# A change to a kernel

A Trainium2 kernel in raw Bass. Each change is traced through the code before it is run; then its result is given, and at the end why.

## The inputs

From the reference program:

~~~python
kernel_name = 'mk_vit_tower_d1_tok_img1024_r4_9b05f6'
~~~

The reference program's inputs, by name, type and shape:

~~~text
x: float32 [32, 3, 96, 96]
L0_tok_W: float32 [256, 768]
L0_tok_b: float32 [256]
L0_tok_cls_token: float32 [1, 1, 256]
L0_tok_pos_embedding: float32 [1, 37, 256]
L0_attn_Wq: float32 [256, 256]
L0_attn_bq: float32 [256]
L0_attn_Wk: float32 [256, 256]
L0_attn_bk: float32 [256]
L0_attn_Wv: float32 [256, 256]
L0_attn_bv: float32 [256]
L0_attn_Wo: float32 [256, 256]
L0_attn_bo: float32 [256]
L0_attn_gamma: float32 [256]
L0_attn_beta: float32 [256]
L0_ffn_switch_w: float32 [256, 8]
L0_ffn_switch_b: float32 [8]
L0_ffn_w1: float32 [8, 256, 1024]
L0_ffn_b1: float32 [8, 1024]
L0_ffn_w2: float32 [8, 1024, 256]
L0_ffn_b2: float32 [8, 256]
~~~

## The kernel

This version passes the check below. Parts that the changes do not touch are left out, as marked.

~~~python
import numpy as np
import concourse.bass as bass
from concourse import mybir
from contextlib import ExitStack
IMAGES, EMBED, PATCH, SIDE, CHANNELS = 32, 256, 16, 96, 3
GRID = SIDE // PATCH
TOKENS = GRID * GRID + 1
PIXELS = CHANNELS * PATCH * PATCH
PER = 3
GROUPS = -(-IMAGES // PER)
T = PER * TOKENS
ROWS = IMAGES * TOKENS
HEADS, HEAD = 16, 16
EXPERTS, HIDDEN = 8, 1024
P = 128
KP, KE, KH = PIXELS // P, EMBED // P, HIDDEN // P
STRIP, STRIPS = 32, 4
BLOCKS = (ROWS + (STRIP - 1) * EXPERTS) // STRIP
QUADS = -(-BLOCKS // STRIPS)
REGION = ROWS
# ... lines 21 to 26 stand in the diff
THRESH = 1
TABLE = {}
def _columns():
    at = 0
    for name, n in (("even", 1), ("odd", 1), ("trash_out", 1), ("descending", EXPERTS),
                    ("first_slot", EXPERTS), ("valid", GROUPS), ("trash_slot", GROUPS), ("token", GROUPS),
                    ("block", BLOCKS), ("block_row", BLOCKS), ("region_row", EXPERTS),
                    ("threshold", EXPERTS * THRESH), ("upto", EXPERTS * EXPERTS), ("expert", EXPERTS)):
# ... lines 35 to 38 left out
def vit_layer(nc, patches, w_embed, position, first_row, w_qk, b_qk, w_v, w_o, rows4, w_switch, b_switch,
              b1, b2, experts, table, identity, masks, no_ids, out):
    f32, bf16, i32 = mybir.dt.float32, mybir.dt.bfloat16, mybir.dt.int32
    ALU, ACT, AX = mybir.AluOpType, mybir.ActivationFunctionType, mybir.AxisListType
    SCALE = float(HEAD) ** -0.5
    ds = bass.ds
    ctx = ExitStack()
    with ctx:
        def sb(name, cols, dt=f32, parts=P):
            return ctx.enter_context(nc.sbuf_tensor(name, [parts, cols], dt))
        def sem(name):
            return ctx.enter_context(nc.semaphore(name))
        MASK_COLS = 4 * T + T + P + T
        ARENA = 6 * KE * HIDDEN + RING * PAY + 4 * HIDDEN + KE * P + 3 * EMBED
        W = sb("expert_weights", EXPERTS * 2 * KE * HIDDEN)
# ... lines 54 to 64 left out
        source_rows = sb("source_rows", QUADS, i32)
        live = sb("live", QUADS)
        arena = sb("arena", ARENA)
        class Places:
            def __init__(self):
                self.at = 0
            def take(self, cols):
                self.at += cols
                assert self.at <= ARENA, self.at
                return arena[:, self.at - cols:self.at]
        tokens_phase, experts_phase = Places(), Places()
        w1_strip = [None] + [experts_phase.take(KE * HIDDEN) for _ in range(STRIPS - 1)]
        w2_strip = [None] + [experts_phase.take(KE * HIDDEN) for _ in range(STRIPS - 1)]
        gathered_rows = [experts_phase.take(PAY) for _ in range(RING)]
# ... lines 79 to 87 left out
        first_row_sb = tokens_phase.take(EMBED)
        attention_weights = tokens_phase.take(KE * HIDDEN)
# ... lines 90 to 94 left out
        rows4_sb = tokens_phase.take(4 * EMBED)
        bv, bo, gamma, beta = (rows4_sb[0:T, i * EMBED:(i + 1) * EMBED] for i in range(4))
        w_switch_sb = sb("w_switch_sb", KE * EXPERTS)
        b_switch_sb = sb("b_switch_sb", EXPERTS)
        masks_sb = tokens_phase.take(MASK_COLS // 2).bitcast(bf16)
        causal, earlier = masks_sb[0:T, 0:4 * T], masks_sb[0:T, 4 * T:5 * T]
        ones_b, ident_b = masks_sb[0:T, 5 * T:5 * T + P], masks_sb[0:T, 5 * T + P:6 * T + P]
        token_rows = tokens_phase.take(KE * HIDDEN)
        hidden, attn, attn_g = (token_rows[:, i * EMBED:j * EMBED] for i, j in (
            (0, IN_FLIGHT), (IN_FLIGHT, IN_FLIGHT + 1), (IN_FLIGHT + 1, IN_FLIGHT + 2)))
        normed = tokens_phase.take(EMBED)
        normedT = tokens_phase.take(KE * T)
        qT = tokens_phase.take(KE * T)
        kT = tokens_phase.take(2 * KE * T)
        values = [tokens_phase.take(VALUES) for _ in range(2)]
        big = tokens_phase.take(2 * HEADS * T)
        probs, probsT = big[:, 0:HEADS * T], big[:, HEADS * T:2 * HEADS * T]
        sums = sb("sums", HEADS)
        inverse = sb("inverse", HEADS)
# ... lines 114 to 120 stand in the diff
        var_eps = sb("var_eps", 3)
        rstd = sb("rstd", 3)
        exponent = sb("exponent", 3)
        top = sb("top", HEADS)
        best = sb("best", 4)
        negated = sb("negated", EXPERTS)
        numer = sb("numer", EXPERTS)
        picks = sb("picks", EXPERTS)
        onehot = sb("onehot", EXPERTS, bf16)
        rank = sb("rank", EXPERTS)
# ... lines 131 to 139 stand in the diff
        scratch = hidden_rows
        b1_turned = payload[1][0:EXPERTS * KH, 0:P]
        of_experts = sb("of_experts", 5 * EXPERTS)
        needs_i = sb("needs_i", 2 * EXPERTS, i32)
        of_quads = sb("of_quads", 4 * QUADS)
# ... lines 145 to 155 left out
        p_b1 = bank[7][0:EXPERTS * KH, 0:P]
        def col(name, parts=P, at=None):
            a, b = TABLE[name]
            if at is None:
                return tab[0:parts, a:b]
            return tab[0:parts, ds(a + at, 1)]
        EMBED_PIECES = 3
        w_embed_loaded = [sem(f"w_embed_loaded_{i}") for i in range(EMBED_PIECES)]
        embed_loaded, qk_loaded, attn_loaded, ffn_loaded = (
            sem("embed_loaded"), sem("qk_loaded"), sem("attn_loaded"), sem("ffn_loaded"))
        second_patches_loaded = sem("second_patches_loaded")
        patches_loaded, embedded, hidden_made = sem("patches_loaded"), sem("embedded"), sem("hidden_made")
        dve_ready = sem("dve_ready")
        a_stats, a_moments = sem("a_stats"), sem("a_moments")
        rstd_made, normed_made = sem("rstd_made"), sem("normed_made")
        var_eps_made = sem("var_eps_made")
        normed_turned, normedT_made = sem("normed_turned"), sem("normedT_made")
        k_made, v_made, k_copied, v_copied = sem("k_made"), sem("v_made"), sem("k_copied"), sem("v_copied")
        scored, top_found, probs_made = sem("scored"), sem("top_found"), sem("probs_made")
        probs_turned, probsT_made = sem("probs_turned"), sem("probsT_made")
        inverted, inverse_made, inverse_turned, inverseT_made, weighed, weightedT_made = (
            sem("inverted"), sem("inverse_made"), sem("inverse_turned"), sem("inverseT_made"),
            sem("weighed"), sem("weightedT_made"))
        projected, attn_made, c_stats, c_moments, attn_g_made = (
            sem("projected"), sem("attn_made"), sem("c_stats"), sem("c_moments"), sem("attn_g_made"))
        beta_added, residual_made, d_stats, d_moments = (
            sem("beta_added"), sem("residual_made"), sem("d_stats"), sem("d_moments"))
        normed2_made, normed2_turned, normed2T_made = (
# ... lines 184 to 194 stand in the diff
        w1_copied = [None] + [sem(f"w1_copied_{s}") for s in range(1, STRIPS - 1)]
        w1_loaded = [sem(f"w1_loaded_{half}") for half in range(2)]
        w2_copied = [None] + [sem(f"w2_copied_{s}") for s in range(1, STRIPS)]
        ffn_out, ffn_read, target_diff, target_made, result_made = (
            sem("ffn_out"), sem("ffn_read"), sem("target_diff"), sem("target_made"), sem("result_made"))
        b1_loaded, b2_loaded = ([sem(f"{name}_{i}") for i in range(n)] for name, n in (("b1_loaded", 2), ("b2_loaded", RING)))
        b1_turn, b1_copied, b1_written = sem("b1_turn"), sem("b1_copied"), sem("b1_written")
        constants_made = sem("constants_made")
# ... lines 203 to 210 stand in the diff
        WEIGHT_LOADS = 16
        ROUTE_STEPS = 6
        SOURCE_READY, TABLE_READY = 15, 19
        START_PRODUCTS, WAIT_PRODUCTS, FETCH_PRODUCTS = 8, 6, 17
        LAST = GROUPS + 4
        FULL = GROUPS
        def hidden_of(g):
            return hidden[0:T, ds(g % IN_FLIGHT * EMBED, EMBED)]
# ... lines 219 to 221 left out
        def runs(t, stage):
            return not isinstance(t, int) or 0 <= t - stage < GROUPS
        def later(g, n=1):
            return not isinstance(g, int) or g >= n
        def steps(eng, step, finish):
            for t in range(FULL):
                step(t, t % 2)
            step(GROUPS, GROUPS % 2)
            finish()
        G = GROUPS - 1
        assert (GROUPS - FULL) % 2 == 0 and G % 2 == 0
        def up_to(count):
            return min(count, GROUPS) if isinstance(count, int) else count
        def turns(q, ring):
            return 16 * (q // ring) + 16
# ... lines 237 to 242 left out
        def w1_of(e):
            return W[:, ds(e * KE * HIDDEN, KE * HIDDEN)]
        def w2_of(e):
            return W[:, ds(W2_AT + e * KE * HIDDEN, KE * HIDDEN)]
        def expert(eng, strip, q):
            at = strip * QUADS + q
            return eng.value_load(expert_in[0:1, at:at + 1], min_val=0, max_val=EXPERTS - 1)
        block = ctx.enter_context(nc.Block(no_gpsimd_drain=True))
        @block.sync
        def _(sp):
            sp.dma_start(patch_sb, patches[0, :, :]).then_inc(patches_loaded, 16)
            for i in range(EMBED_PIECES):
                piece = slice(i * KP * EMBED // EMBED_PIECES, (i + 1) * KP * EMBED // EMBED_PIECES)
                sp.dma_start(w_embed_sb[:, piece], w_embed[:, piece]).then_inc(w_embed_loaded[i], 16)
            sp.dma_start(position_sb[0:T, :], position).then_inc(embed_loaded, 16)
            sp.dma_start(first_row_sb[0:T, :], first_row).then_inc(embed_loaded, 16)
            sp.dma_start(ident[:, :], identity).then_inc(embed_loaded, 16)
            sp.dma_start(second_patches, patches[1, :, :]).then_inc(second_patches_loaded, 16)
            for dst, src in ((w_qk_sb, w_qk), (b_qk_sb, b_qk), (tab, table)):
                sp.dma_start(dst[:, :], src).then_inc(qk_loaded, 16)
            sp.dma_start(big[0:T, 0:masks_sb.shape[1]], masks).then_inc(qk_loaded, 16)
# ... lines 264 to 270 stand in the diff
                    .then_inc(patches_loaded, 16)
            each = W.shape[1] // WEIGHT_LOADS
# ... lines 273 to 288 stand in the diff
                if t >= spread:
                    load_weights(early + t - spread)
                elif t >= 1:
                    for n in range(early * (t - 1) // (spread - 1), early * t // (spread - 1)):
                        load_weights(n)
# ... lines 294 to 310 stand in the diff
                    if q:
                        sp.wait_ge(ffn_hidden, halves(q - 1, half))
                    sp.dma_start(w1_half(w1_strip[3], half),
# ... lines 314 to 321 stand in the diff
        def _(pool):
            def settled():
                pool.sem_inc(pool_passed)
            def inverse_deviations(t):
                for stage, moments_sem in ((0, a_moments), (3, c_moments), (4, d_moments)):
                    if runs(t, stage):
                        pool.wait_ge(moments_sem, t - stage + 1)
                        settled()
                for stage, used_sem in ((1, normed_made), (4, residual_made), (5, normed2_made)):
                    if runs(t, stage):
                        pool.wait_ge(used_sem, t - stage + 1)
                        settled()
                variance = moments[0:T, :].rearrange("p (i c) -> p i c", c=2)[:, :, 1]
                nc.gpsimd.tensor_scalar(var_eps[0:T, :], variance, EPS, None, ALU.add).then_inc(var_eps_made, 1)
                pool.wait_ge(var_eps_made, t + 1)
                settled()
                nc.gpsimd.tensor_tensor(rstd[0:T, :], var_eps[0:T, :], exponent[0:T, :], ALU.pow).then_inc(rstd_made, 1)
            def add_beta(g):
                pool.wait_ge(normed_made, g + 1)
# ... lines 341 to 411 stand in the diff
                    pool.wait_ge(hidden_read, halves(q - 2, 1))
                    settled()
                nc.gpsimd.indirect_dma_start(b1_rows[q % 2], None, b1_dram[:, :],
                                             bass.IndirectOffsetOnAxis(expert_of[:, q:q + 1], 0)) \
                    .then_inc(b1_loaded[q % 2], 16)
            def fetch_b2(q):
                pool.wait_ge(x_turned, q + 1)
                settled()
                nc.gpsimd.indirect_dma_start(gathered_rows[q % RING][:, EMBED:2 * EMBED], None, b2_table,
                                             bass.IndirectOffsetOnAxis(expert_of[:, q:q + 1], 0)) \
                    .then_inc(b2_loaded[q % RING], 16)
            def store(q):
                if q:
                    pool.wait_ge(stored, 16 * q)
                    settled()
                pool.wait_ge(target_made, q + 1)
                settled()
                pool.wait_ge(result_made, q + 1)
# ... lines 430 to 457 stand in the diff
                    fetch_b2(q + 1)
            store(QUADS - 2)
            store(QUADS - 1)
            pool.wait_ge(stored, 16 * QUADS)
        @block.scalar
        def _(act):
            def copy_q_and_k(g):
                act.wait_ge(k_made, g + 1)
                if later(g):
                    act.wait_ge(scored, 2 * g)
                for c in range(KE):
# ... lines 469 to 471 left out
                    for parity, name in enumerate(("even", "odd")):
                        to = (2 * c + parity) * T
                        ins = nc.scalar.activation(kT[:, to:to + T], p_k[:, at], ACT.Identity,
                                                   bias=k_bias[:, KE * parity + c:KE * parity + c + 1],
                                                   scale=col(name))
                ins.then_inc(k_copied, 1)
            def copy_probsT(g):
                if later(g):
# ... lines 480 to 515 left out
            def route_numer(g):
# ... lines 517 to 519 left out
                nc.scalar.activation(numer[0:T, :], negated[0:T, :], ACT.Exp, bias=best[0:T, 0:1], scale=-1.0,
                                     accum_out=best[0:T, 2:3]).then_inc(numer_made, 1)
# ... lines 522 to 547 left out
                route_numer(G)
            steps(act, step, finish)
# ... lines 550 to 557 stand in the diff
                nc.scalar.activation(w1_half(w1_strip[2], half), w1_half(w1_of(e), half), ACT.Copy) \
                    .then_inc(w1_copied[2], 1)
# ... lines 560 to 581 left out
            for q in range(QUADS):
# ... lines 583 to 597 left out
        def _(pe):
            mm, turn = nc.tensor.matmul, nc.tensor.transpose
            def keep_clock(products, tile=ident):
                for _ in range(products):
                    mm(bank[6][:, 0:P], tile[:, 0:P], tile[:, 0:P], start=True, stop=True)
            def embed(g):
# ... lines 604 to 606 left out
                else:
                    pe.wait_ge(patches_loaded, 16 * g if later(g) else 16)
# ... lines 609 to 673 left out
            def weigh(g, place):
                pe.wait_ge(v_copied, g + 1)
                if later(g):
# ... lines 677 to 689 left out
            def project_out(g):
                pe.wait_ge(weightedT_made, g + 1)
                for k in range(KE):
# ... lines 693 to 705 stand in the diff
                pe.wait_ge(normed2T_made, g + 1)
                for k in range(KE):
                    ins = mm(route_banks[other][1], n2T_places[other][:, k * T:(k + 1) * T],
                             w_switch_sb[:, k * EXPERTS:(k + 1) * EXPERTS],
                             start=(k == 0), stop=(k == KE - 1))
                ins.then_inc(logits_made, 1)
            def count(g, other=0):
                pe.wait_ge(route_steps, ROUTE_STEPS * g + 5)
                mm(route_banks[other][2], earlier, onehot[0:T, :], start=True, stop=True)
                mm(route_banks[other][3], ones_b, onehot[0:T, :], start=True, stop=True).then_inc(ranked, 1)
            def step(t, place):
# ... lines 717 to 739 left out
                if early:
                    keep_clock(WAIT_PRODUCTS)
# ... lines 742 to 748 stand in the diff
                    turn_normed(t)
                    turn(p_b1, b1_sb[:, :], ident[:, :]).then_inc(b1_turn, 1)
# ... lines 751 to 754 left out
            def finish():
                count(G - 3)
# ... lines 757 to 769 stand in the diff
            pe.wait_ge(dve_ready, 1)
            keep_clock(START_PRODUCTS, values[0])
# ... lines 772 to 779 stand in the diff
            def turn_rows(q):
                pe.wait_ge(gathered[q % RING], turns(q, RING))
                if q:
                    pe.wait_ge(xT_made, q)
                rows = gathered_rows[q % RING]
# ... lines 785 to 787 left out
            def first_layer(e, q):
                pe.wait_ge(xT_made, q + 1)
                for half in range(2):
# ... lines 791 to 795 left out
                    for k in range(KE):
                        at = k * HIDDEN + half * HIDDEN // 2
                        for strip in range(STRIPS):
                            if strip == 0:
                                w1 = W[:, ds(e * KE * HIDDEN + at, HIDDEN // 2)]
# ... lines 801 to 849 left out
        def _(dve):
            v = nc.vector
            def settled():
                dve.sem_inc(dve_passed)
            def mean(i):
                return moments[0:T, 2 * i:2 * i + 1]
            def row_stats(i, rows, made, g, stats_sem):
                dve.wait_ge(made, g + 1)
                settled()
                v.bn_stats(stats[0:T, 6 * i:6 * i + 6], rows).then_inc(stats_sem, 1)
            def row_moments(i, g, stats_sem, moments_sem):
                dve.wait_ge(stats_sem, g + 1)
                settled()
                v.bn_aggr(moments[0:T, 2 * i:2 * i + 2], stats[0:T, 6 * i:6 * i + 6]).then_inc(moments_sem, 1)
            def embed_rows(g):
                dve.wait_ge(embedded, g + 1)
                if later(g, IN_FLIGHT):
                    dve.wait_ge(payload_copied, 2 * (g - IN_FLIGHT) + 2)
                v.tensor_tensor(hidden_of(g), p_h, position_sb[0:T, :], ALU.add) \
                    .then_inc(hidden_made, 1)
            def inverse_deviations(t):
                if runs(t, 3):
                    scale_attention(t - 3)
                if runs(t, 2) and t <= GROUPS:
                    widen_inverse(t - 2)
                dve.wait_ge(rstd_made, t + 1)
            def normalize(g):
                if later(g):
# ... lines 878 to 887 stand in the diff
                dve.wait_ge(attn_g_made, g + 1)
                h = hidden_of(g)
                v.scalar_tensor_tensor(h, attn_g[0:T, :], rstd[0:T, 1:2], h, ALU.mult, ALU.add) \
                    .then_inc(residual_made, 1)
            def find_top(g, half):
                if half == 0 and later(g):
# ... lines 894 to 899 left out
            def copy_values(g, place):
                dve.wait_ge(v_made, g + 1)
                v.tensor_tensor(values[place][0:T, :].rearrange("p (h d) -> p h d", h=HEADS)[:, :, 0:HEAD],
                                p_v.rearrange("p (h d) -> p h d", h=HEADS),
                                bv.rearrange("p (h d) -> p h d", h=HEADS), ALU.add).then_inc(v_copied, 1)
            def invert(g):
                dve.wait_ge(probs_made, 4 * g + 4)
                if later(g):
                    dve.wait_ge(inverse_made, g)
                v.reciprocal(inverse[0:T, :], sums[0:T, :]).then_inc(inverted, 1)
            def widen_inverse(g):
                dve.wait_ge(inverted, g + 1)
                if later(g):
# ... lines 913 to 915 left out
            def divide(g):
                dve.wait_ge(inverseT_made, g + 1)
                if later(g):
                    dve.wait_ge(projected, g)
                v.tensor_tensor(weightedT[:, :], p_oT, inverseT[:, :], ALU.mult).then_inc(weightedT_made, 1)
            def attention_rows(g):
                dve.wait_ge(projected, g + 1)
                v.tensor_tensor(attn[0:T, :], p_y, bo, ALU.add).then_inc(attn_made, 1)
            def scale_attention(g):
                dve.wait_ge(c_moments, g + 1)
                v.scalar_tensor_tensor(attn_g[0:T, :], attn[0:T, :], mean(1), gamma, ALU.subtract, ALU.mult) \
                    .then_inc(attn_g_made, 1)
            def pick(g, other=0):
                n = ROUTE_STEPS * g
                dve.wait_ge(logits_made, g + 1)
                if later(g):
                    dve.wait_ge(numer_made, g)
                v.scalar_tensor_tensor(negated[0:T, :], route_banks[other][1], -1.0, b_switch_sb[0:T, :],
                                       ALU.mult, ALU.subtract).then_inc(route_steps, 1)
                dve.wait_ge(route_steps, n + 1)
                v.tensor_reduce(best[0:T, 0:1], negated[0:T, :], AX.X, ALU.min).then_inc(route_steps, 1)
                dve.wait_ge(route_steps, n + 2)
                v.scalar_tensor_tensor(picks[0:T, :], negated[0:T, :], best[0:T, 0:1], col("descending", T),
                                       ALU.is_equal, ALU.mult).then_inc(route_steps, 1)
                dve.wait_ge(route_steps, n + 3)
                v.tensor_reduce(best[0:T, 1:2], picks[0:T, :], AX.X, ALU.max).then_inc(route_steps, 1)
                dve.wait_ge(route_steps, n + 4)
                if later(g):
# ... lines 944 to 952 stand in the diff
                    dve.wait_ge(own_rank, 4 * g)
                v.tensor_tensor(rank[0:T, :], route_banks[other][2], next_slot[0:T, :], ALU.add) \
                    .then_inc(own_rank, 1)
# ... lines 956 to 975 stand in the diff
            def d_row_moments(g):
                row_stats(2, hidden_of(g), residual_made, g, d_stats)
                row_moments(2, g, d_stats, d_moments)
            def step(t, place):
                if runs(t, 0):
# ... lines 981 to 991 stand in the diff
                    v.tensor_copy(masks_sb[0:T, :], big[0:T, 0:masks_sb.shape[1]]).then_inc(dve_ready, 1)
                    v.tensor_scalar(q_bias[:, :], b_qk_sb[:, 0:KE], SCALE, None, ALU.mult).then_inc(dve_ready, 1)
                    for parity, name in enumerate(("even", "odd")):
                        v.tensor_scalar(k_bias[:, KE * parity:KE * (parity + 1)], b_qk_sb[:, KE:2 * KE],
                                        col(name), None, ALU.mult).then_inc(dve_ready, 1)
                inverse_deviations(t)
# ... lines 998 to 1004 stand in the diff
                    copy_values(t - 1, place)
# ... lines 1006 to 1027 left out
            def place_constants():
                v.tensor_scalar(strip_i[:, :], col("trash_out"), -float(ROWS), None, ALU.add) \
                    .then_inc(constants_made, 1)
                dve.wait_ge(constants_made, 1)
                v.tensor_scalar(strip_i[:, :], strip_i[:, :], 5, None, ALU.logical_shift_right) \
                    .then_inc(constants_made, 1)
                dve.wait_ge(constants_made, 2)
                v.tensor_copy(strip_f[:, :], strip_i[:, :]).then_inc(constants_made, 1)
                dve.wait_ge(constants_made, 3)
                v.tensor_scalar(block_of[:, :], col("block").rearrange("p (q s) -> p q s", s=STRIPS)[:, :, 0],
# ... lines 1038 to 1044 stand in the diff
            v.memset(values[1][:, :], 0.0).then_inc(dve_ready, 1)
            dve.wait_ge(dve_ready, 2)
            dve.wait_ge(embed_loaded, 16 * EMBED_LOADS)
            v.tensor_tensor(position_sb[0:T, :], position_sb[0:T, :], first_row_sb[0:T, :], ALU.add) \
# ... lines 1049 to 1083 stand in the diff
                n[0] += 1
                ins.then_inc(tables_steps, 1)
# ... lines 1086 to 1094 left out
            E, Q, B = EXPERTS, QUADS, BLOCKS
# ... lines 1096 to 1104 left out
            dve.wait_ge(own_rank, 4 * GROUPS)
            dve.wait_ge(constants_made, 5)
            link(v.tensor_scalar(padded, next_slot[:, :], float(STRIP - 1), None, ALU.add))
            link(v.tensor_scalar(shifted, padded, 5, None, ALU.logical_shift_right))
            link(v.scalar_tensor_tensor(needs, col("first_slot"), -1.0 / STRIP, shifted, ALU.mult, ALU.add))
# ... lines 1110 to 1147 left out
            def add_b1(q, half):
                if half == 0:
                    dve.wait_ge(b1_loaded[q % 2], turns(q, 2))
# ... lines 1151 to 1154 left out
                v.tensor_tensor(hidden_rows[:, at], p_hidden[half][:, :], b1_rows[q % 2][:, at], ALU.add) \
                    .then_inc(hidden_read, 1)
            def aim(q):
                dve.wait_ge(gathered[q % RING], turns(q, RING))
# ... lines 1159 to 1162 left out
                v.scalar_tensor_tensor(target_f[:, :], gathered_rows[q % RING][:, PAY - 1:PAY], col("trash_out"),
                                       live[:, q:q + 1], ALU.subtract, ALU.mult).then_inc(target_diff, 1)
                dve.wait_ge(target_diff, q + 1)
                v.tensor_tensor(target[:, q % 2:q % 2 + 1], target_f[:, :], col("trash_out"), ALU.add) \
                    .then_inc(target_made, 1)
            def combine(q):
                r = q % RING
                rows = gathered_rows[r]
                dve.wait_ge(ffn_out, halves(q, 1))
                dve.wait_ge(b2_loaded[r], turns(q, RING))
                if q:
                    dve.wait_ge(result_made, q)
                v.tensor_tensor(ffn_sum, p_ffn[q % 2][:, 0:EMBED], rows[:, EMBED:2 * EMBED], ALU.add) \
                    .then_inc(ffn_read, 1)
                dve.wait_ge(ffn_read, q + 1)
# ... lines 1178 to 1185 stand in the diff
            copy_w1(e1, 0, 1)
            copy_w2(e1, e3, 0, 0)
            copy_w2(e1, e3, 0, 1)
            for q in range(QUADS):
# ... lines 1190 to 1194 left out
                if q + 1 < QUADS:
# ... lines 1196 to 1198 left out
                if q + 1 < QUADS:
# ... lines 1200 to 1203 left out
            copy_w2(before1, before3, QUADS - 1, 1)
            combine(QUADS - 2)
            aim(QUADS - 1)
            combine(QUADS - 1)
def _constants():
# ... lines 1209 to 1220 left out
    token = T * np.arange(GROUPS)[None, :] + row[:, None]
# ... lines 1222 to 1233 left out
    return tab, np.eye(P, dtype=np.float32), masks
# ... lines 1235 to 1276 left out
~~~

## The check

Each version is built for the chip and then run in the instruction-level simulator with its race detector on. The run must end, and the outputs must be finite and agree with the reference within bounds. A version can fail by a data race, a semaphore race, a deadlock, NaN or inf, wrong values, a read of memory that it has not written, or a refusal by the build. The simulator fills memory that was never written with NaN and refuses most reads of bytes that still belong to an earlier tile. The race detector takes semaphore waits and drains, with what follows from them, as order. Queue order serves between TensorE's matmuls and transposes, except in the row-tile case below; on another engine it does not order a compute instruction's write after an earlier compute instruction's read, whatever the distance. It also counts as data races, when nothing orders them, two engines on one PSUM bank and 32-partition quadrant, reads included; two matmuls from different row tiles of one tiling mode into one bank and quadrant; and two Pool instructions in which different Q7 cores both read or both write the same 16 partitions, the cores being counted from each operand's start partition. A wait on an engine's compute instruction covers its earlier compute instructions. Most reads of SBUF or PSUM bytes last written under another tensor's name are refused, padding included.

## Change 1, to the kernel above

~~~diff
--- before.py
+++ after.py
@@ -21,6 +21,7 @@
 PAY = 2 * EMBED + 2
 RING = 4
 IN_FLIGHT = 6
+PAYLOADS = 3
 VALUES = 2 * HEADS * HEAD
 EPS = 1e-5
 MASKED = -1e30
@@ -114,7 +115,7 @@
         inverse_wide = tokens_phase.take(EMBED)
         inverseT = tokens_phase.take(KE * T)
         weightedT = tokens_phase.take(KE * T)
-        payload = [tokens_phase.take(PAY) for _ in range(2)]
+        payload = [tokens_phase.take(PAY) for _ in range(PAYLOADS)]
         normed2T = tokens_phase.take(KE * T)
         stats = sb("stats", 18)
         moments = sb("moments", 6)
@@ -131,9 +132,7 @@
         rank_own = sb("rank_own", EXPERTS)
         next_slot = sb("next_slot", EXPERTS)
         slot_f = sb("slot_f", 1)
-        slot = sb("slot", 2, i32)
-        token_ids = sb("token_ids", GROUPS, i32)
-        token_of = sb("token_of", RING, i32)
+        slot = sb("slot", PAYLOADS, i32)
         target_f = sb("target_f", 1)
         unused = sb("unused", 1)
         target = sb("target", 2, i32)
@@ -184,11 +183,10 @@
             sem("normed2_made"), sem("normed2_turned"), sem("normed2T_made"))
         logits_made, route_steps, numer_made = sem("logits_made"), sem("route_steps"), sem("numer_made")
         ranked, payload_copied = sem("ranked"), sem("payload_copied")
-        ids_cleared = sem("ids_cleared")
-        ids_scattered, rows_written = ([sem(f"{name}_{i}") for i in range(2)] for name in ("ids_scattered", "rows_written"))
+        row_cleared = sem("row_cleared")
+        rows_scattered = [sem(f"rows_scattered_{i}") for i in range(PAYLOADS)]
         tables_steps = sem("tables_steps")
-        ids_gathered, gathered = (
-            [sem(f"{name}_{r}") for r in range(RING)] for name in ("ids_gathered", "gathered"))
+        gathered = [sem(f"gathered_{r}") for r in range(RING)]
         stored = sem("stored")
         x_turned, xT_made, ffn_hidden, hidden_read, hT_turned, gelu_made = (
             sem("x_turned"), sem("xT_made"), sem("ffn_hidden"), sem("hidden_read"), sem("hT_turned"), sem("gelu_made"))
@@ -203,8 +201,7 @@
         prob_made = sem("prob_made")
         sp_passed, pool_passed, dve_passed = sem("sp_passed"), sem("pool_passed"), sem("dve_passed")
         own_rank = sem("own_rank")
-        rows_dram = nc.dram_tensor("rows_dram", (GROUPS * T, PAY), f32).ap()
-        ids_dram = nc.dram_tensor("ids_dram", (EXPERTS * REGION + P, 1), i32).ap()
+        rows_dram = nc.dram_tensor("rows_dram", (EXPERTS * REGION + P, PAY), i32).ap()
         b1_dram = nc.dram_tensor("b1_dram", (EXPERTS, HIDDEN), f32).ap()
         b2_table = b2.rearrange("p (e n) -> (p e) n", n=EMBED)
         EMBED_LOADS, QK_LOADS, ATTN_LOADS = 3, 4, 6
@@ -264,7 +261,9 @@
             for dst, src in ((w_v_sb, w_v), (rows4_sb, rows4), (w_o_sb, w_o), (w_switch_sb, w_switch),
                              (b_switch_sb, b_switch), (b1_sb, b1)):
                 sp.dma_start(dst[:, :], src).then_inc(attn_loaded, 16)
-            sp.dma_start(ids_dram, no_ids).then_inc(ids_cleared, 16)
+            unowned = (EXPERTS - 1) * REGION - 1
+            sp.dma_start(rows_dram[unowned:unowned + 1, :], no_ids[0:PAY, :].rearrange("n a -> a n")) \
+                .then_inc(row_cleared, 16)
             def load_patches(g):
                 sp.wait_ge(embedded, g)
                 sp.dma_start(patch_sb, patches[ds(g, 1), :, :].rearrange("a p n -> (a p) n")) \
@@ -273,16 +272,6 @@
             early, spread = WEIGHT_LOADS - (GROUPS - 5), 5
             def load_weights(n):
                 sp.dma_start(W[:, ds(n * each, each)], experts[:, ds(n * each, each)]).then_inc(ffn_loaded, 16)
-            def write_rows(g, place):
-                sp.wait_ge(payload_copied, 2 * g + 2)
-                sp.sem_inc(sp_passed)
-                sp.wait_ge(prob_made, g + 1)
-                sp.sem_inc(sp_passed)
-                sp.wait_ge(normed2_made, g + 1)
-                if g >= 2:
-                    sp.sem_inc(sp_passed)
-                    sp.wait_ge(rows_written[place], 16 * (g // 2))
-                sp.dma_start(rows_dram[ds(g * T, T), :], payload[place][0:T, :]).then_inc(rows_written[place], 16)
             def step(t, place):
                 if runs(t + 1, 0) and not (isinstance(t, int) and t == 0):
                     load_patches(t + 1)
@@ -294,17 +283,11 @@
                 if t == 3:
                     sp.wait_ge(b1_copied, 1)
                     sp.dma_start(b1_dram.rearrange("e (f n) -> (e f) n", n=P), b1_turned).then_inc(b1_written, 16)
-                if runs(t, 5):
-                    write_rows(t - 5, 1 - place)
             for t in range(GROUPS - 2):
                 step(t, t % 2)
             for n in range(WEIGHT_LOADS - 2, WEIGHT_LOADS):
                 load_weights(n)
-            for t in range(GROUPS - 2, LAST):
-                if runs(t + 1, 0):
-                    load_patches(t + 1)
-                write_rows(t - 5, (t - 5) % 2)
-            write_rows(G, G % 2)
+            load_patches(G)
             def load_w1(q):
                 e = expert(sp, 3, q)
                 for half in range(2):
@@ -314,8 +297,7 @@
                                  w1_half(experts[:, ds(e * KE * HIDDEN, KE * HIDDEN)], half)) \
                         .then_inc(w1_loaded[half], 16)
             sp.wait_ge(tables_steps, TABLE_READY)
-            sp.wait_ge(rows_written[0], 16 * (GROUPS // 2 + 1))
-            sp.wait_ge(rows_written[1], 16 * (GROUPS // 2))
+            sp.wait_ge(payload_copied, 2 * GROUPS)
             for q in range(QUADS):
                 load_w1(q)
         @block.gpsimd
@@ -341,71 +323,63 @@
                 settled()
                 h = hidden_of(g)
                 nc.gpsimd.tensor_tensor(h, h, beta, ALU.add).then_inc(beta_added, 1)
-            def fill_payload(g, place):
-                if later(g, 2):
-                    pool.wait_ge(rows_written[place], 16 * (g // 2))
+            def fill_payload(g):
+                if g >= PAYLOADS:
+                    pool.wait_ge(rows_scattered[g % PAYLOADS], 16 * (g // PAYLOADS))
                     settled()
                 elif g == 1:
                     pool.wait_ge(b1_written, 16)
                     settled()
                 pool.wait_ge(d_stats, g + 1)
                 settled()
-                nc.gpsimd.tensor_copy(payload[place][0:T, 0:EMBED], hidden_of(g)).then_inc(payload_copied, 1)
-                nc.gpsimd.tensor_copy(payload[place][0:T, PAY - 1:PAY], col("token", T, g)) \
+                nc.gpsimd.tensor_copy(payload[g % PAYLOADS][0:T, 0:EMBED], hidden_of(g)).then_inc(payload_copied, 1)
+                nc.gpsimd.tensor_copy(payload[g % PAYLOADS][0:T, PAY - 1:PAY], col("token", T, g)) \
                     .then_inc(payload_copied, 1)
-            def scatter_ids(g, place):
-                if g >= 2:
-                    pool.wait_ge(ids_scattered[place], 16 * (g // 2))
-                    settled()
+            def scatter_rows(g):
+                i = g % PAYLOADS
+                pool.wait_ge(payload_copied, 2 * g + 2)
+                settled()
+                pool.wait_ge(normed2_made, g + 1)
+                settled()
+                pool.wait_ge(prob_made, g + 1)
+                settled()
                 pool.wait_ge(route_steps, ROUTE_STEPS * g + ROUTE_STEPS)
                 settled()
-                slots = bass.IndirectOffsetOnAxis(slot[0:T, place:place + 1], 0)
-                nc.gpsimd.indirect_dma_start(ids_dram[:, :], slots, token_ids[0:T, g:g + 1], None) \
-                    .then_inc(ids_scattered[place], 16)
+                nc.gpsimd.indirect_dma_start(rows_dram[:, :], bass.IndirectOffsetOnAxis(slot[0:T, i:i + 1], 0),
+                                             payload[i][0:T, :].bitcast(i32), None).then_inc(rows_scattered[i], 16)
             def step(t, place):
                 inverse_deviations(t)
                 if t == 1:
                     pool.wait_ge(qk_loaded, 16 * QK_LOADS)
                     pool.wait_ge(attn_loaded, 16 * ATTN_LOADS)
                 if t == 4:
-                    pool.wait_ge(ids_cleared, 16)
-                    pool.wait_ge(constants_made, 6)
+                    pool.wait_ge(row_cleared, 16)
                 if runs(t, 1):
                     add_beta(t - 1)
                 if runs(t, 4):
-                    fill_payload(t - 4, place)
+                    fill_payload(t - 4)
                 if runs(t, 5):
-                    scatter_ids(t - 5, 1 - place)
+                    scatter_rows(t - 5)
             def finish():
                 inverse_deviations(GROUPS + 1)
-                scatter_ids(G - 3, 1)
-                fill_payload(G - 2, 0)
-                fill_payload(G - 1, 1)
+                scatter_rows(G - 3)
+                fill_payload(G - 2)
+                fill_payload(G - 1)
                 inverse_deviations(GROUPS + 2)
-                scatter_ids(G - 2, 0)
+                scatter_rows(G - 2)
                 inverse_deviations(GROUPS + 3)
-                fill_payload(G, 0)
-                scatter_ids(G - 1, 1)
-                scatter_ids(G, 0)
+                fill_payload(G)
+                scatter_rows(G - 1)
+                scatter_rows(G)
             pool.wait_ge(dve_ready, 2)
             steps(pool, step, finish)
-            def find(q):
-                r = q % RING
-                if q >= RING:
-                    pool.wait_ge(gathered[r], turns(q - RING, RING))
-                    settled()
-                nc.gpsimd.indirect_dma_start(token_of[:, r:r + 1], None, ids_dram[:, :],
-                                             bass.IndirectOffsetOnAxis(source_rows[:, q:q + 1], 0)) \
-                    .then_inc(ids_gathered[r], 16)
             def fetch(q):
                 r = q % RING
                 if q >= RING:
                     pool.wait_ge(result_made, q - RING + 1)
                     settled()
-                pool.wait_ge(ids_gathered[r], turns(q, RING))
-                settled()
-                nc.gpsimd.indirect_dma_start(gathered_rows[r], None, rows_dram[:, :],
-                                             bass.IndirectOffsetOnAxis(token_of[:, r:r + 1], 0)) \
+                nc.gpsimd.indirect_dma_start(gathered_rows[r].bitcast(i32), None, rows_dram[:, :],
+                                             bass.IndirectOffsetOnAxis(source_rows[:, q:q + 1], 0)) \
                     .then_inc(gathered[r], 16)
             def fetch_b1(q):
                 if q >= 2:
@@ -430,28 +404,21 @@
                 settled()
                 nc.gpsimd.indirect_dma_start(out[:, :], bass.IndirectOffsetOnAxis(target[:, q % 2:q % 2 + 1], 0),
                                              result[q % 2], None).then_inc(stored, 16)
-            pool.wait_ge(ids_scattered[0], 16 * (GROUPS // 2 + 1))
-            pool.wait_ge(ids_scattered[1], 16 * (GROUPS // 2))
             pool.wait_ge(tables_steps, SOURCE_READY)
-            find(0)
-            find(1)
-            pool.wait_ge(rows_written[0], 16 * (GROUPS // 2 + 1))
-            pool.wait_ge(rows_written[1], 16 * (GROUPS // 2))
+            for i in range(PAYLOADS):
+                pool.wait_ge(rows_scattered[i], 16 * len(range(i, GROUPS, PAYLOADS)))
+            fetch(0)
             pool.wait_ge(b1_written, 16)
-            fetch(0)
             pool.wait_ge(tables_steps, TABLE_READY)
             fetch_b1(0)
             fetch(1)
             fetch_b1(1)
-            find(2)
             fetch_b2(0)
             for q in range(QUADS):
                 if q >= 2:
                     store(q - 2)
                 if q + 2 < QUADS:
                     fetch(q + 2)
-                if q + 3 < QUADS:
-                    find(q + 3)
                 if q + 2 < QUADS:
                     fetch_b1(q + 2)
                 if q + 1 < QUADS:
@@ -550,8 +517,7 @@
             act.wait_ge(attn_loaded, 16 * ATTN_LOADS)
             nc.scalar.activation(unused[:, :], b1_sb[:, 0:1], ACT.Gelu_apprx_tanh)
             act.wait_ge(tables_steps, TABLE_READY)
-            act.wait_ge(rows_written[0], 16 * (GROUPS // 2 + 1))
-            act.wait_ge(rows_written[1], 16 * (GROUPS // 2))
+            act.wait_ge(payload_copied, 2 * GROUPS)
             def copy_w1(e, q, half):
                 if q:
                     act.wait_ge(ffn_hidden, halves(q - 1, half))
@@ -693,13 +659,13 @@
                     ins = mm(p_y, weightedT[:, k * T:(k + 1) * T], w_o_sb[:, k * EMBED:(k + 1) * EMBED],
                              start=(k == 0), stop=(k == KE - 1))
                 ins.then_inc(projected, 1)
-            def turn_normed2(g, place, counted, other=0):
+            def turn_normed2(g, counted, other=0):
                 pe.wait_ge(normed2_made, g + 1)
                 if later(counted):
                     pe.wait_ge(own_rank, 4 * counted)
                 for c in range(KE):
                     ins = turn(route_banks[other][0][:, c * T:(c + 1) * T],
-                               payload[place][0:T, EMBED + c * P:EMBED + (c + 1) * P],
+                               payload[g % PAYLOADS][0:T, EMBED + c * P:EMBED + (c + 1) * P],
                                ident[0:T, 0:T])
                 ins.then_inc(normed2_turned, 1)
             def route(g, other=0):
@@ -742,7 +708,7 @@
                 if runs(t, 0) and not early:
                     turn_normed(t)
                 if runs(t, 4):
-                    turn_normed2(t - 4, place, t - 4)
+                    turn_normed2(t - 4, t - 4)
                 if runs(t, 1):
                     score(t - 1)
                 if early:
@@ -757,13 +723,13 @@
                 turn_probs(G)
                 weigh(G, (G + 1) % 2)
                 turn_inverse(G)
-                turn_normed2(G - 2, 0, G - 2)
+                turn_normed2(G - 2, G - 2)
                 route(G - 2, 0)
                 project_out(G)
                 count(G - 2, 0)
-                turn_normed2(G - 1, 1, 0, other=1)
+                turn_normed2(G - 1, 0, other=1)
                 route(G - 1, 1)
-                turn_normed2(G, 0, G - 1)
+                turn_normed2(G, G - 1)
                 count(G - 1, 1)
                 route(G, 0)
                 count(G, 0)
@@ -772,8 +738,6 @@
             steps(pe, step, finish)
             pe.wait_ge(ffn_loaded, 16 * WEIGHT_LOADS)
             pe.wait_ge(tables_steps, TABLE_READY)
-            keep_clock(FETCH_PRODUCTS)
-            pe.wait_ge(ids_gathered[0], 16)
             keep_clock(FETCH_PRODUCTS)
             def rows_of(strip):
                 return slice(strip * STRIP, (strip + 1) * STRIP)
@@ -878,10 +842,10 @@
                     dve.wait_ge(normed_turned, g)
                 v.tensor_scalar(normed[0:T, :], hidden_of(g), mean(0), rstd[0:T, 0:1],
                                 ALU.subtract, ALU.mult).then_inc(normed_made, 1)
-            def normalize2(g, place):
-                if later(g, 2):
-                    dve.wait_ge(rows_written[place], 16 * (g // 2))
-                v.tensor_scalar(payload[place][0:T, EMBED:2 * EMBED], hidden_of(g), mean(2),
+            def normalize2(g):
+                if g >= PAYLOADS:
+                    dve.wait_ge(rows_scattered[g % PAYLOADS], 16 * (g // PAYLOADS))
+                v.tensor_scalar(payload[g % PAYLOADS][0:T, EMBED:2 * EMBED], hidden_of(g), mean(2),
                                 rstd[0:T, 2:3], ALU.subtract, ALU.mult).then_inc(normed2_made, 1)
             def add_residual(g):
                 dve.wait_ge(beta_added, g + 1)
@@ -944,9 +908,9 @@
                     dve.wait_ge(ranked, g)
                 v.tensor_scalar(onehot[0:T, :], picks[0:T, :], best[0:T, 1:2], col("valid", T, g),
                                 ALU.is_equal, ALU.mult).then_inc(route_steps, 1)
-            def top_prob(g, place):
+            def top_prob(g):
                 dve.wait_ge(numer_made, g + 1)
-                v.reciprocal(payload[place][0:T, 2 * EMBED:2 * EMBED + 1], best[0:T, 2:3]).then_inc(prob_made, 1)
+                v.reciprocal(payload[g % PAYLOADS][0:T, 2 * EMBED:2 * EMBED + 1], best[0:T, 2:3]).then_inc(prob_made, 1)
             def rank_rows(g, other=0):
                 dve.wait_ge(ranked, g + 1)
                 if later(g):
@@ -956,20 +920,21 @@
             def keep_own_rank(g):
                 dve.wait_ge(own_rank, 4 * g + 1)
                 v.tensor_tensor(rank_own[0:T, :], rank[0:T, :], onehot[0:T, :], ALU.mult).then_inc(own_rank, 1)
-            def set_slots(g, place, other=0):
+            def set_slots(g, other=0):
                 dve.wait_ge(own_rank, 4 * g + 2)
                 v.tensor_reduce(slot_f[0:T, :], rank_own[0:T, :], AX.X, ALU.add).then_inc(own_rank, 1)
                 v.tensor_tensor(next_slot[:, :], route_banks[other][3], next_slot[:, :], ALU.add) \
                     .then_inc(own_rank, 1)
                 dve.wait_ge(own_rank, 4 * g + 3)
-                if later(g, 2):
-                    dve.wait_ge(ids_scattered[place], 16 * (g // 2))
-                v.tensor_tensor(slot[0:T, place:place + 1], slot_f[0:T, :], col("trash_slot", T, g), ALU.add) \
+                i = g % PAYLOADS
+                if g >= PAYLOADS:
+                    dve.wait_ge(rows_scattered[i], 16 * (g // PAYLOADS))
+                v.tensor_tensor(slot[0:T, i:i + 1], slot_f[0:T, :], col("trash_slot", T, g), ALU.add) \
                     .then_inc(route_steps, 1)
-            def place_rows(g, place, other=0):
+            def place_rows(g, other=0):
                 rank_rows(g, other)
                 keep_own_rank(g)
-                set_slots(g, place, other)
+                set_slots(g, other)
             def a_row_moments(g):
                 row_stats(0, hidden_of(g), hidden_made, g, a_stats)
                 row_moments(0, g, a_stats, a_moments)
@@ -981,11 +946,11 @@
                     embed_rows(t)
                     a_row_moments(t)
                 if runs(t, 5):
-                    place_rows(t - 5, 1 - place)
+                    place_rows(t - 5)
                 if runs(t, 2):
                     invert(t - 2)
                 if runs(t, 5):
-                    top_prob(t - 5, 1 - place)
+                    top_prob(t - 5)
                 if isinstance(t, int) and t == 1:
                     dve.wait_ge(qk_loaded, 16 * QK_LOADS)
                     v.tensor_copy(next_slot[:, :], col("first_slot")).then_inc(dve_ready, 1)
@@ -998,7 +963,7 @@
                 if runs(t, 0):
                     normalize(t)
                 if runs(t, 4):
-                    normalize2(t - 4, place)
+                    normalize2(t - 4)
                 if runs(t, 1):
                     if isinstance(t, int) and t == 1:
                         dve.wait_ge(attn_loaded, 16 * ATTN_LOADS)
@@ -1038,7 +1003,6 @@
                                 strip_f[:, :], None, ALU.add).then_inc(constants_made, 1)
                 v.scalar_tensor_tensor(region_of[:, :], strip_f[:, :].broadcast_to([P, EXPERTS]), -float(STRIP),
                                        col("region_row"), ALU.mult, ALU.add).then_inc(constants_made, 1)
-                v.tensor_copy(token_ids[:, :], col("token")).then_inc(constants_made, 1)
             v.memset(values[0][:, :], 0.0).then_inc(dve_ready, 1)
             v.memset(moments[:, :], 1.0)
             v.memset(exponent[:, :], -0.5)
@@ -1049,35 +1013,35 @@
                 .then_inc(dve_ready, 1)
             dve.wait_ge(dve_ready, 3)
             def finish():
-                top_prob(G - 3, 1)
-                place_rows(G - 3, 1)
+                top_prob(G - 3)
+                place_rows(G - 3)
                 invert(G)
                 widen_inverse(G)
                 inverse_deviations(GROUPS + 1)
-                normalize2(G - 2, 0)
+                normalize2(G - 2)
                 divide(G)
                 add_residual(G - 1)
                 d_row_moments(G - 1)
                 pick(G - 2, 0)
                 attention_rows(G)
-                top_prob(G - 2, 0)
+                top_prob(G - 2)
                 rank_rows(G - 2)
                 row_stats(1, attn[0:T, :], attn_made, G, c_stats)
                 keep_own_rank(G - 2)
                 row_moments(1, G, c_stats, c_moments)
-                set_slots(G - 2, 0)
+                set_slots(G - 2)
                 inverse_deviations(GROUPS + 2)
                 add_residual(G)
-                normalize2(G - 1, 1)
+                normalize2(G - 1)
                 d_row_moments(G)
                 inverse_deviations(GROUPS + 3)
-                normalize2(G, 0)
+                normalize2(G)
                 pick(G - 1, 1)
-                top_prob(G - 1, 1)
-                place_rows(G - 1, 1, 1)
+                top_prob(G - 1)
+                place_rows(G - 1, 1)
                 pick(G, 0)
-                top_prob(G, 0)
-                place_rows(G, 0, 0)
+                top_prob(G)
+                place_rows(G, 0)
             steps(dve, step, finish)
             n = [0]
             def made(ins):
@@ -1178,8 +1142,7 @@
                 v.scalar_tensor_tensor(result[q % 2], ffn_sum, rows[:, PAY - 2:PAY - 1], rows[:, 0:EMBED],
                                        ALU.mult, ALU.add).then_inc(result_made, 1)
             dve.wait_ge(ffn_loaded, 16 * WEIGHT_LOADS)
-            dve.wait_ge(rows_written[0], 16 * (GROUPS // 2 + 1))
-            dve.wait_ge(rows_written[1], 16 * (GROUPS // 2))
+            dve.wait_ge(payload_copied, 2 * GROUPS)
             dve.wait_ge(tables_steps, TABLE_READY + 1)
             e1, e3 = expert(dve, 1, 0), expert(dve, 3, 0)
             copy_w1(e1, 0, 0)
~~~

### Trace

1. Hunks in order.
 - Constants: `PAYLOADS = 3`.
 - `payload` becomes three takes of `tokens_phase`.
 - `slot` widens to 3 columns; `token_ids` and `token_of` go.
 - Semaphores: `ids_*` and `rows_written` go; `row_cleared` and three `rows_scattered` come.
 - `rows_dram` becomes `(EXPERTS * REGION + P, PAY)` i32; `ids_dram` goes.
 - SP: one row is cleared, `write_rows` goes, and the strip loads wait on `payload_copied`.
 - Pool: `scatter_rows` sends payload rows straight to their slots; `fetch` gathers by `source_rows`; `find` goes.
 - ACT: weight copies wait on `payload_copied`.
 - PE: `turn_normed2` indexes `g % PAYLOADS`; one clock filler goes.
 - DVE: `normalize2`, `top_prob` and `set_slots` use the three-way index; `token_ids` goes; the last wait changes.

2. Numbers. TOKENS = 37, T = 111, GROUPS = 11, G = 10, ROWS = REGION = 1184, BLOCKS = (1184 + 248)//32 = 44, QUADS = 11, PAY = 514. `rows_dram` has 9600 rows. `unowned` = 7*1184 - 1 = 8287, in range. `no_ids[0:PAY, :]` is 514 by 1, rearranged to 1 by 514, i32 to i32, so no cast is asked of SP; the Trainium skill (DMA page) ties casts to GpSimd. The payload is bitcast to i32 at equal width, and `gathered_rows[r].bitcast(i32)` takes the same words back. The operands are legal on their queues.

3. Space. `ARENA` = 12288 + 2056 + 4096 + 256 + 768 = 19464 columns. The third payload adds 514 columns, but the takes of lines 79 to 87 are left out, so the total cannot be formed. `take` would assert at build time; nothing printed shows that it does.

4. Payload reuse. Does group 3 overwrite group 0 while its scatter reads? `fill_payload(3)` waits `rows_scattered[0] >= 16`, and `normalize2(3)` waits the same. `top_prob(3)` has no such wait, but sits behind `normalize2(3)`, whose wait already held on that engine. Middle, g = 7: slot 1, 16*(7//3) = 32, scatters 1 and 4. Last, g = 10: slot 1, 48, scatters 1, 4 and 7. Counts match.

5. PE reads `payload[g % 3]` in `turn_normed2(g)`. Could `normalize2(g + 3)` pass it? It follows scatter g, which waits `ROUTE_STEPS * g + ROUTE_STEPS`; those steps need `logits_made`, which needs the copied transposes. PE's read is complete by then. `payload[1]` also holds `b1_turned`; `fill_payload(1)` still waits `b1_written`, and `normalize2(1)` writes columns 256 to 511, outside its 128.

6. Scatter contents. `scatter_rows(g)` waits `payload_copied` 2g+2 (columns 0:256 and 513), `normed2_made` (256:512), `prob_made` (512) and the slot through `route_steps`. All 514 columns are written first. `slot[0:T, i]` is rewritten by `set_slots(g + 3)` after the same completion count.

7. Can a semaphore count mix two DMAs? The DMA page warns about two in flight on one semaphore. Scatter g+3 follows `fill_payload(g + 3)` on Pool, which waited scatter g in full. One per semaphore is in flight. Final counts: slots 0 and 1 have four scatters, slot 2 has three; `len(range(i, 11, 3))` gives 4, 4, 3. Closed.

8. Is there a deadlock? In DVE step t, `place_rows(t-5)` waits scatter t-8, issued in Pool step t-3. `normalize2(t-4)` waits scatter t-7, Pool step t-2. Pool's scatter t-5 waits `prob_made`, given in DVE step t after `place_rows(t-5)` and before DVE waits for `rstd_made` of t, while Pool's `inverse_deviations(t)` precedes the scatter. No cycle. In the tail, `scatter_rows(8)` needs `top_prob(8)` and `set_slots(8)`, both ahead of DVE's `inverse_deviations(GROUPS + 2)`. `fill_payload(9)` needs `d_row_moments(9)`, also ahead. `normalize2(10)` needs scatter 7, issued first in Pool's finish. `set_slots(10)` needs the same. It drains.

9. Overlay. SP, ACT and DVE previously waited until the payload's DMA reads were done; now they wait `payload_copied >= 22`. Does a strip load overwrite a payload still read by scatter 10? The strips occupy arena columns 0 to 12287, since they are the first six takes of `experts_phase`. Printed token takes ahead of the payload sum to 256 + 2048 + 1024 + 397 + 2048 + 256 + 222 + 222 + 444 + 1024 + 3552 + 256 + 222 + 222 = 12193, before the left-out takes. Those must hold at least 95 columns for the payload to start beyond the strips. `w_embed_sb` alone spans `KP * EMBED` = 1536; if it is a token take, as its loading suggests, the payload lies beyond 12288. The strips then overlay hidden rows and other token buffers, and `payload_copied` covers Pool's last read of hidden.

10. Gathered rows may overlay payloads, but `fetch(0)` follows all three `rows_scattered` waits on Pool, and b1 and b2 gathers follow it. DVE's `scratch = hidden_rows` in the table stage is a different matter: `own_rank` 44 does not order it after scatter 8, which reads `payload[2]`. Whether `hidden_rows` meets `payload[2]` depends on lines 79 to 87, left out. This stays a possible race, not a shown one.

11. Unwritten slots. All of `ids_dram` was cleared; now one row of `rows_dram` is. A strip of 32 past an expert's count has slots that no scatter writes. If `source_rows` names them, the gather reads unwritten DRAM, and `target` would not be trash unless `live` is 0 there. `source_rows` and `live` are computed in lines left out. Printed facts: `live[:, q:q + 1]` is a per-partition factor, so it can be row by row, and the row chosen, 8287, is specific. That fits a formula that can send dead rows there. Row 8287 is owned only if all 1184 tokens pick expert 6. Its i32 ids read as f32 would be small finite values if they are small nonnegative integers, and a zero `live` sends its target to trash. This cannot be closed from print.

12. Order of the clear. `row_cleared` is waited in Pool step 4, before the first scatter in step 5, so no write races with it, and Pool's later gathers come after it. `constants_made` now reaches 5, and DVE's `dve.wait_ge(constants_made, 5)` agrees; Pool's wait for 6 is removed with its increment. `ids_gathered` has lost its waiter on PE along with its increments.

13. Forecast. Every printed count and order closes. The riskiest new access is the gather by `source_rows` from a mostly uncleared `rows_dram`. Next comes the third payload's overlay with `scratch`. Neither fault is shown by the printed lines, so a pass is forecast with real doubt.

Verdict before the run: it passes the check (chance of passing: 62 in 100).

### Result

The version passed the check. It also gave the right result on a Trainium2 chip.

## Why change 1 passed

A near version failed with a data race:

~~~text
RaceCondition: Single-core race (core 0)
WRITE(arena) without proper synchronization with prior op READ(arena) which is Pool instruction #76, but this WRITE is only synchronized with Pool instructions through #75.
Prior Instruction I-747 :  PL TensorCopy out=[dt.float32@arena_set+15165:[[19464, 111], [1, 256]]] in=[dt.float32@arena_set+7207:[[19464, 111], [1, 256]]]  update:S[payload_copied]++1
Current Instruction I-6034 : DVE TensorCopy out=[dt.float32@arena_set+7168:[[19464, 128], [1, 1024]]] in=[dt.float32@expert_weights_set:R[DVE_tmp_6039][[32768, 128], [1, 1024]]]  update:S[w2_copied_1]++1
~~~

From that version to this one (the hunks that bear on the fault; 6 others are left out):

~~~diff
--- before.py
+++ after.py
@@ -1141,4 +1143,5 @@
                                        ALU.mult, ALU.add).then_inc(result_made, 1)
             dve.wait_ge(ffn_loaded, 16 * WEIGHT_LOADS)
+            dve.wait_ge(payload_copied, 2 * GROUPS)
             dve.wait_ge(tables_steps, TABLE_READY + 1)
             e1, e3 = expert(dve, 1, 0), expert(dve, 3, 0)
~~~

The risky place is the arena overlay. The expert strips are the first six takes of `experts_phase`, so `w2_strip[1]` covers arena columns 6144 to 8191, where token-phase `hidden` also lies.

Before the change, DVE waited on both `rows_written` semaphores ahead of its first strip copy. `write_rows` waited `payload_copied` at `2 * g + 2`, so those waits also covered Pool's copies out of `hidden`. Removing the row stores removes that cover. `own_rank` does not replace it, because nothing DVE then waits for follows Pool's copy of group 10: `set_slots(10)` waits only for scatters 1, 4 and 7.

The near version lacks DVE's `payload_copied` wait. The message names the pair: Pool I-747 reads 256 columns from 7207, and DVE I-6034 writes 1024 from 7168, with Pool ordered only through #75. The destination 15165 with group 10 in `payload[1]` fits `fill_payload(G)`.

In the passing version `dve.wait_ge(payload_copied, 2 * GROUPS)` needs 22, which is two increments for each of 11 groups, so the last hidden copy is complete. The deciding rule is the check's, seen in the message: a cross-engine write needs a wait covering the earlier read. The Trainium skill's architecture page likewise calls unsynced concurrent access a real hazard.

The trace in hindsight. The forecast was right. Step 9 decided it: the strips overlay hidden rows, and `payload_copied` covers Pool's last read of them. The message bears out step 9's inference that the payloads lie past the strips: 15165 is above 12288. The pass settles, for the simulated run, the arena space of step 3, the `scratch` doubt of step 10 and the gather of uncleared rows in step 11. Those three rested on left-out lines, as did step 9's guess about `w_embed_sb`. Step 13 ranked the gather as the riskiest access, while the near version broke at the overlay of step 9.

To carry over. When a change removes a DMA whose completion wait also covered an earlier engine's reads, list every buffer later overlaid on those bytes and check that each overwriting engine still waits for the last reader.
